# A change to a kernel

A Trainium2 kernel in raw Bass. Each change is traced through the code before it is run; then its result is given, and at the end why.

## The inputs

The reference program's inputs, by name, type and shape:

~~~text
L0_attn_hidden_states: float32 [4, 512, 512]
L0_attn_w_q_down: float32 [512, 192]
L0_attn_w_q_up_nope: float32 [192, 4096]
L0_attn_w_q_up_rope: float32 [192, 2048]
L0_attn_w_kv_down: float32 [512, 64]
L0_attn_w_k_rope: float32 [512, 64]
L0_attn_w_uk: float32 [4096, 64]
L0_attn_w_uv: float32 [4096, 64]
L0_attn_w_out: float32 [4096, 512]
L0_ffn_W_base: float32 [512, 512]
L0_ffn_b_base: float32 [512]
L0_ffn_lora_A: float32 [16, 8, 512]
L0_ffn_lora_B: float32 [16, 512, 8]
L0_ffn_router_W: float32 [16, 512]
L0_ffn_router_b: float32 [16]
L0_ffn_domain_prior: float32 [16]
L0_ffn_active: int32 [4]
~~~

## The kernel

This version passes the check below. Parts that the changes do not touch are left out, as marked.

~~~python
from contextlib import ExitStack
import numpy as np
import concourse.bass as bass
from concourse import mybir
F32 = mybir.dt.float32
F32R = mybir.dt.float32r
BF16 = mybir.dt.bfloat16
I32 = mybir.dt.int32
ALU = mybir.AluOpType
ACT = mybir.ActivationFunctionType
AX = mybir.AxisListType.X
P = 128
NB, S, D = 4, 512, 512
ST = S // P
KC = D // P
H = 32
QL, KVL, DN, DR, DV = 192, 64, 128, 64, 128
HD = KVL + DR
HALF = DR // 2
NE, R = 4, 8
NZ = NE * R
EPS_LN = 1e-5
EPS_PRIOR = 1e-12
LORA_SCALE = 16.0 / 8.0
SCORE_SCALE = float(np.float32(1.0) / np.sqrt(np.float32(DN + DR)))
MASKED = -1e30
PAIRS = H // 2
STEPS = 3 * ST
FIRST, DOWN = ST, 2 * ST
OH = D // 2
W0 = OH + NZ + NE
WB = W0 + OH
DC = QL + KVL + DR
UNITS = 5
BODY_PAIRS = 4
BODY = UNITS * BODY_PAIRS
BODIES = PAIRS // BODY_PAIRS
MEMBERS = (
# ... lines 39 to 44 left out
RING = 4
T_LAG = 3
PV_SLOT = {1: 0, 3: 1, 4: 2}
PV_GROUP = (0, 0, 1, 1, 2)
OUT_SLOT = {0: 0, 1: 1, 2: 2, 4: 3}
TAIL = UNITS + 1
ACT_BANKS = (0, 2, 4)
ACT_COPIES = (1, 1, 2, 2, 3)
DVE_COPIES = (0, 1, 1, 2, 2)
_INS = ["L0_attn_hidden_states", "L0_attn_w_q_down", "L0_attn_w_q_up_nope", "L0_attn_w_q_up_rope",
# ... lines 55 to 67 left out
def build(nc, hidden, w_q_down, w_q_up_nope, w_q_up_rope, w_kv_down, w_k_rope, w_uk, w_uv, w_out,
          W_base, b_base, lora_A, lora_B, router_W, router_b, domain_prior, active,
          rope_cos, rope_sin, out):
    with ExitStack() as ctx:
        def sem(name):
            return ctx.enter_context(nc.semaphore(name))
# ... lines 74 to 76 left out
        def place(name, shape, dt, at=None):
            size = int(np.prod(shape[1:])) * mybir.dt.size(dt)
            size = (size + 31) // 32 * 32
            where = cursor if at is None else at
            t = nc.alloc_sbuf_tensor_at(name, list(shape), dt, offset=where[0])
            where[0] += size
            assert where[0] <= sbuf_end, (name, where[0] - sbuf_end)
            return t
        wb_hi = place("wb_hi", [P, KC, WB], F32R)
        wb_lo = place("wb_lo", [P, KC, WB], F32R)
        lora_up = place("lora_up", [P, D], F32R)
        wd_hi = place("wd_hi", [P, KC, DC], F32R)
        wd_lo = place("wd_lo", [P, KC, DC], F32R)
        wq1_hi = place("wq1_hi", [P, H, HD], F32R)
        wq1_lo = place("wq1_lo", [P, H, HD], F32R)
        wq2 = place("wq2", [P, H, HD], F32R)
        x_sb = place("x_sb", [P, ST, D], F32)
# ... lines 94 to 98 left out
        cos_sb = place("cos_sb", [P, ST, HALF], F32)
        sin_sb = place("sin_sb", [P, ST, 2, HALF], F32)
        ident = place("ident", [P, P], F32)
# ... lines 102 to 104 left out
        def columns(at, n):
            return small[:, at:at + n]
# ... lines 107 to 113 left out
        region_a = [cursor[0]]
        wo_hi = place("wo_hi", [P, PAIRS, D], F32R)
        wo_lo = place("wo_lo", [P, PAIRS, D], F32R)
        region_b0 = cursor[0]
        nope_a = [place(f"nope_a{i}", [P, 4, DN], F32, region_a) for i in range(2)]
        nope_b = [place(f"nope_b{i}", [64, 4, DN], F32, region_a) for i in range(2)]
        nopeT_a = place("nopeT_a", [P, 4, P], F32, region_a)
        nopeT_b = place("nopeT_b", [P, 4, 2, 64], F32, region_a)
        uk_sb = place("uk_sb", [P, H, KVL], F32, region_a)
        rope_a = place("rope_a", [P, H, DR], F32, region_a)
        rope_bb = place("rope_bb", [P, H, DR], F32, region_a)
        rb = [region_b0]
        wbase_nat = place("wbase_nat", [P, KC, D], F32, rb)
        lora_nat = place("lora_nat", [NZ + NE, D], F32, rb)
        up_nat = place("up_nat", [P, KC, P], F32, rb)
        up_b = place("up_b", [P, KC, NE, R], F32, rb)
        down_nat = place("down_nat", [P, KC, DC], F32, rb)
# ... lines 131 to 162 left out
        Y = [ctx.enter_context(nc.psum_tensor(f"Y{i}", [P, 2, 512], F32)) for i in range(2)]
        XZ = [ctx.enter_context(nc.psum_tensor(f"XZ{i}", [P, 2, 512], F32)) for i in range(2)]
        X, Z = [xz[:, 0, :] for xz in XZ], [xz[:, 1, :] for xz in XZ]
        score_ps, probT_ps = X, Z
        o_ps, out_ps, q_ps, qT_ps = Y[0][:, 0, :], Y[0][:, 1, :], Y[1][:, 0, :], Y[1][:, 1, :]
        last_out_ps = (Y[0][:, 1, :], Y[1][:, 0, :], Y[1][:, 1, :], Y[0][:, 0, :])
        def f32(t):
            return t.bitcast(F32)
        active_in, x_in = sem("active_in"), [sem(f"x_in{t}") for t in range(ST)]
        tables_in, ffn_in, gather_in = sem("tables_in"), sem("ffn_in"), sem("gather_in")
        down_in, qside_in = sem("down_in"), sem("qside_in")
        nope_in = [sem(f"nope_in{i}") for i in range(2)]
        out_in = [sem(f"out_in{i}") for i in range(2)]
        ident_set, masks_set, up_zeroed = sem("ident_set"), sem("masks_set"), sem("up_zeroed")
        up_filled = sem("up_filled")
        ffnT_ps, ffn_hi, ffn_lo = sem("ffnT_ps"), sem("ffn_hi"), sem("ffn_lo")
        upT_ps, up_hi, up_lo = sem("upT_ps"), sem("up_hi"), sem("up_lo")
        prior_eps, prior_ln, prior_done = sem("prior_eps"), sem("prior_ln"), sem("prior_done")
        down_hi_set, rope_hi_set, prep_dve = sem("down_hi_set"), sem("rope_hi_set"), sem("prep_dve")
        nopeT_ps, nopeTa_set, nopeTb_set = sem("nopeT_ps"), sem("nopeTa_set"), sem("nopeTb_set")
        fold_ps, fold_hi, fold_lo = sem("fold_ps"), sem("fold_hi"), sem("fold_lo")
        outw_ps, outw_hi, outw_lo = sem("outw_ps"), sem("outw_hi"), sem("outw_lo")
        G4 = H // 4
        GATHERED = 5 * NE + 1
        def loop(eng, start, end):
            return nc.Fori(start, end, engines=(eng.engine,), hint_back_edge=True)
        def rounds(eng, n, body):
            body(0)
            with loop(eng, 1, n) as i:
                body(i)
        def first(i):
            return isinstance(i, int) and i == 0
        with nc.Block() as block:
            @block.sync
            def _(sp):
                sp.dma_start(active_sb[:], active.unsqueeze(0)).then_inc(active_in, 16)
                for t in range(ST):
                    sp.dma_start(x_sb[:, t, :], hidden[0, t * P:(t + 1) * P, :]).then_inc(x_in[t], 16)
                sp.dma_start(wbase_nat[:], W_base.rearrange("(c p) h -> p c h", p=P)).then_inc(ffn_in, 16)
                sp.dma_start(bias_nat[:], b_base.rearrange("(c p) -> p c", p=P),
                             allow_slow_non_contiguous=True).then_inc(gather_in, 16)
                sp.wait_ge(active_in, 16)
                for e in range(NE):
                    a = sp.value_load(active_sb[0:1, e:e + 1], min_val=0, max_val=lora_A.shape[0] - 1)
                    sp.dma_start(lora_nat[e * R:(e + 1) * R, :],
                                 lora_A[bass.ds(a, 1), :, :].rearrange("e r h -> (e r) h")).then_inc(gather_in, 16)
                    sp.dma_start(lora_nat[NZ + e:NZ + e + 1, :], router_W[bass.ds(a, 1), :]).then_inc(gather_in, 16)
                    sp.dma_start(up_b[:, :, e, :],
                                 lora_B[bass.ds(a, 1), :, :].rearrange("e (c p) r -> p (e c) r", p=P)
                                 ).then_inc(gather_in, 16)
                    sp.dma_start(router_row[:, e:e + 1],
                                 router_b[bass.ds(a, 1)].unsqueeze(0).broadcast_to([P, 1])).then_inc(gather_in, 16)
                    sp.dma_start(prior_raw[:, e:e + 1],
                                 domain_prior[bass.ds(a, 1)].unsqueeze(0).broadcast_to([P, 1])).then_inc(gather_in, 16)
                def load_nope(i):
                    for j in range(2):
                        g = 2 * i + j
                        if not first(i):
                            sp.wait_ge(nopeT_ps, g - 1)
                        cols = bass.ds(g * (4 * DN), 4 * DN)
                        sp.dma_start(nope_a[j][:], w_q_up_nope[0:P, cols]
                                     .rearrange("q (h d) -> q h d", d=DN)).then_inc(nope_in[j], 16)
                        sp.dma_start(nope_b[j][:], w_q_up_nope[P:QL, cols]
                                     .rearrange("q (h d) -> q h d", d=DN)).then_inc(nope_in[j], 16)
                rounds(sp, G4 // 2, load_nope)
                def load_out(i):
                    for j in range(2):
                        g = 2 * i + j
                        if not first(i):
                            sp.wait_ge(outw_ps, g - 1)
                        rows = bass.ds(g * (4 * DV), 4 * DV)
                        sp.dma_start(uv_nat[j][:], w_uv[rows, :]
                                     .rearrange("(h d) r -> d h r", d=DV)).then_inc(out_in[j], 16)
                        sp.dma_start(wout_nat[j][:], w_out[rows, :]
                                     .rearrange("(h d) o -> d h o", d=DV)).then_inc(out_in[j], 16)
                rounds(sp, G4 // 2, load_out)
            @block.gpsimd
            def _(pool):
                pool.memset(ident[:], 0.0).then_inc(ident_set, 1)
                pool.memset(causal[:], 0.0).then_inc(ident_set, 1)
                pool.memset(ones, 1.0)
                pool.memset(eps, EPS_LN)
                pool.memset(minus_half, -0.5)
                pool.memset(up_nat[:], 0.0).then_inc(up_zeroed, 1)
                pool.wait_ge(ident_set, 2)
                pool.affine_select(out=ident[:], in_=ident[:], compare_op=ALU.not_equal, fill=1.0, base=0,
                                   pattern=[[-1, P]], channel_multiplier=1).then_inc(ident_set, 1)
                pool.affine_select(out=causal[:], in_=causal[:], compare_op=ALU.is_ge, fill=MASKED, base=0,
                                   pattern=[[-1, P]], channel_multiplier=1).then_inc(masks_set, 1)
                pool.wait_ge(ident_set, 3)
                pool.tensor_copy(ident_bf[:], ident[:]).then_inc(masks_set, 1)
            @block.scalar
            def _(act):
                act.dma_start(cos_sb[:], rope_cos).then_inc(tables_in, 16)
                act.dma_start(sin_sb[:], rope_sin).then_inc(tables_in, 16)
                act.dma_start(down_nat[:, :, 0:QL], w_q_down.rearrange("(c p) n -> p c n", p=P)).then_inc(down_in, 16)
                act.dma_start(down_nat[:, :, QL:QL + KVL],
                              w_kv_down.rearrange("(c p) n -> p c n", p=P)).then_inc(down_in, 16)
                act.dma_start(down_nat[:, :, QL + KVL:DC],
                              w_k_rope.rearrange("(c p) n -> p c n", p=P)).then_inc(down_in, 16)
                act.dma_start(uk_sb[:], w_uk.rearrange("(h d) r -> d h r", d=DN)).then_inc(qside_in, 16)
                act.dma_start(rope_a[:], w_q_up_rope[0:P, :].rearrange("q (h d) -> q h d", d=DR)).then_inc(qside_in, 16)
                for j in range(2):
                    act.dma_start(rope_bb[64 * j:64 * j + 64, :, :],
                                  w_q_up_rope[P:QL, :].rearrange("q (h d) -> q h d", d=DR)).then_inc(qside_in, 16)
                for c in range(KC):
                    act.wait_ge(ffnT_ps, c + 1)
                    nc.scalar.activation(wb_hi[:, c, 0:OH], Y[c % 2][:, 0, 0:OH], ACT.Copy)
                    nc.scalar.activation(wb_hi[:, c, W0:WB], Y[c % 2][:, 0, OH:D], ACT.Copy)
                    nc.scalar.activation(wb_hi[:, c, OH:W0], Y[c % 2][:, 1, 0:NZ + NE], ACT.Copy).then_inc(ffn_hi, 1)
                act.wait_ge(upT_ps, 1)
                nc.scalar.activation(lora_up[:], Z[0][:], ACT.Copy).then_inc(up_hi, 1)
                act.wait_ge(down_in, 48)
                nc.scalar.activation(wd_hi[:], down_nat[:], ACT.Copy).then_inc(down_hi_set, 1)
                act.wait_ge(qside_in, 64)
                nc.scalar.activation(wq1_hi[:, :, KVL:HD], rope_a[:], ACT.Copy)
                nc.scalar.activation(wq2[:, :, KVL:HD], rope_bb[:], ACT.Copy).then_inc(rope_hi_set, 1)
                def query_hi(g):
                    act.wait_ge(nopeT_ps, g + 1)
                    nc.scalar.activation(nopeT_a[:], X[0][:].rearrange("p (h q) -> p h q", h=4),
                                         ACT.Copy).then_inc(nopeTa_set, 1)
                    act.wait_ge(fold_ps, g + 1)
                    nc.scalar.activation(wq1_hi[:, bass.ds(4 * g, 4), 0:KVL],
                                         Z[1][:, 0:256].rearrange("p (h r) -> p h r", h=4), ACT.Copy)
                    nc.scalar.activation(wq2[:, bass.ds(4 * g, 4), 0:KVL],
                                         Z[1][:, 256:512].rearrange("p (h r) -> p h r", h=4),
                                         ACT.Copy).then_inc(fold_hi, 1)
                rounds(act, G4, query_hi)
                act.wait_ge(fold_lo, G4)
                def output_hi(i):
                    for j in range(2):
                        act.wait_ge(outw_ps, 2 * i + j + 1)
                        nc.scalar.activation(wo_hi[:, bass.ds(4 * i + 2 * j, 2), :], Y[j][:],
                                             ACT.Copy).then_inc(outw_hi, 1)
                rounds(act, G4 // 2, output_hi)
                act.wait_ge(prior_eps, 1)
                nc.scalar.activation(prior_row, prior_raw[:], ACT.Ln).then_inc(prior_ln, 1)
            @block.tensor
            def _(pe):
                pe.wait_ge(ident_set, 3)
                pe.wait_ge(ffn_in, 16)
                pe.wait_ge(gather_in, 16 * GATHERED)
                for c in range(KC):
                    if c >= 2:
                        pe.wait_ge(ffn_hi, c - 1)
                        pe.wait_ge(ffn_lo, c - 1)
                    for o in range(KC):
                        nc.tensor.transpose(Y[c % 2][:, 0, o * P:(o + 1) * P],
                                            wbase_nat[:, o, c * P:(c + 1) * P], ident[:])
                    nc.tensor.transpose(Y[c % 2][:, 1, 0:NZ + NE], lora_nat[:, c * P:(c + 1) * P],
                                        ident[0:NZ + NE, 0:NZ + NE]).then_inc(ffnT_ps, 1)
                pe.wait_ge(up_filled, 1)
                for o in range(KC):
                    last = nc.tensor.transpose(Z[0][:, o * P:(o + 1) * P], up_nat[:, o, :], ident[:])
                last.then_inc(upT_ps, 1)
                pe.wait_ge(qside_in, 64)
                def fold_query(i):
                    for j in range(2):
                        g = 2 * i + j
                        pe.wait_ge(nope_in[j], 32 * (i + 1))
                        for h in range(4):
                            nc.tensor.transpose(X[0][:, h * P:(h + 1) * P], nope_a[j][:, h, :], ident[:])
                        for h in range(4):
                            last = nc.tensor.transpose(X[1][:, h * 64:(h + 1) * 64], nope_b[j][:, h, :],
                                                       ident[0:64, 0:64])
                        last.then_inc(nopeT_ps, 1)
                        pe.wait_ge(nopeTa_set, g + 1)
                        pe.wait_ge(nopeTb_set, g + 1)
                        if not (first(i) and j == 0):
                            pe.wait_ge(fold_hi, g)
                            pe.wait_ge(fold_lo, g)
                        for h in range(4):
                            uk = uk_sb[:, bass.ds(4 * g + h, 1), :].rearrange("p a r -> p (a r)")
                            nc.tensor.matmul(Z[1][:, h * KVL:(h + 1) * KVL], nopeT_a[:, h, :], uk,
                                             start=True, stop=True)
                            last = nc.tensor.matmul(Z[1][:, 256 + h * KVL:256 + (h + 1) * KVL],
                                                    nopeT_b[:, h, :, :].rearrange("p a q -> p (a q)"), uk,
                                                    start=True, stop=True)
                        last.then_inc(fold_ps, 1)
                rounds(pe, G4 // 2, fold_query)
                def fold_output(i):
                    for j in range(2):
                        g = 2 * i + j
                        pe.wait_ge(out_in[j], 32 * (i + 1))
                        if not first(i):
                            pe.wait_ge(outw_hi, g - 1)
                            pe.wait_ge(outw_lo, g - 1)
                        for h in range(4):
                            c = 64 * (h % 2)
                            last = nc.tensor.matmul(Y[j][c:c + 64, h // 2, :], uv_nat[j][:, h, :],
                                                    wout_nat[j][:, h, :], start=True, stop=True,
                                                    tile_position=(0, c))
                        last.then_inc(outw_ps, 1)
                rounds(pe, G4 // 2, fold_output)
            @block.vector
            def _(dve):
                nc.vector.memset(f32(cq_lo[64:P, 1, :]), 0.0)
                dve.wait_ge(gather_in, 16 * GATHERED)
                dve.wait_ge(up_zeroed, 1)
                for j in range(2):
                    nc.vector.tensor_copy(up_nat[:, :, 64 * j:64 * j + NZ], up_b[:].rearrange("p c e r -> p c (e r)"))
                    last = nc.vector.tensor_copy(up_nat[:, :, 64 * j + NZ:64 * j + NZ + 1], bias_nat[:].unsqueeze(2))
                last.then_inc(up_filled, 1)
                nc.vector.tensor_scalar(prior_raw[:], prior_raw[:], EPS_PRIOR, None, ALU.add).then_inc(prior_eps, 1)
                for c in range(KC):
                    dve.wait_ge(ffn_hi, c + 1)
                    nc.vector.tensor_tensor(wb_lo[:, c, 0:OH], Y[c % 2][:, 0, 0:OH], f32(wb_hi[:, c, 0:OH]), ALU.subtract)
                    nc.vector.tensor_tensor(wb_lo[:, c, W0:WB], Y[c % 2][:, 0, OH:D], f32(wb_hi[:, c, W0:WB]),
                                            ALU.subtract)
                    nc.vector.tensor_tensor(wb_lo[:, c, OH:W0], Y[c % 2][:, 1, 0:NZ + NE], f32(wb_hi[:, c, OH:W0]),
                                            ALU.subtract).then_inc(ffn_lo, 1)
                dve.wait_ge(up_hi, 1)
                nc.vector.tensor_tensor(lora_up[64:P, :], Z[0][64:P, :], f32(lora_up[64:P, :]),
                                        ALU.subtract).then_inc(up_lo, 1)
                dve.wait_ge(down_hi_set, 1)
                nc.vector.tensor_tensor(wd_lo[:], down_nat[:], f32(wd_hi[:]), ALU.subtract)
                dve.wait_ge(rope_hi_set, 1)
                nc.vector.tensor_tensor(wq1_lo[:, :, KVL:HD], rope_a[:], f32(wq1_hi[:, :, KVL:HD]), ALU.subtract)
                nc.vector.tensor_tensor(wq2[64:P, :, KVL:HD], rope_bb[64:P, :, :], f32(wq2[64:P, :, KVL:HD]), ALU.subtract)
                def query_lo(g):
                    dve.wait_ge(nopeT_ps, g + 1)
                    nc.vector.tensor_copy(nopeT_b[:], X[1][:, 0:256].rearrange("p (h q) -> p h q", h=4).unsqueeze(2)
                                          .broadcast_to([P, 4, 2, 64])).then_inc(nopeTb_set, 1)
                    dve.wait_ge(fold_hi, g + 1)
                    heads = bass.ds(4 * g, 4)
                    nc.vector.tensor_tensor(wq1_lo[:, heads, 0:KVL],
                                            Z[1][:, 0:256].rearrange("p (h r) -> p h r", h=4),
                                            f32(wq1_hi[:, heads, 0:KVL]), ALU.subtract)
                    nc.vector.tensor_tensor(wq2[64:P, heads, 0:KVL],
                                            Z[1][64:P, 256:512].rearrange("p (h r) -> p h r", h=4),
                                            f32(wq2[64:P, heads, 0:KVL]), ALU.subtract).then_inc(fold_lo, 1)
                rounds(dve, G4, query_lo)
                def output_lo(i):
                    for j in range(2):
                        dve.wait_ge(outw_hi, 2 * i + j + 1)
                        pairs = bass.ds(4 * i + 2 * j, 2)
                        nc.vector.tensor_tensor(wo_lo[:, pairs, :], Y[j][:], f32(wo_hi[:, pairs, :]),
                                                ALU.subtract).then_inc(outw_lo, 1)
                rounds(dve, G4 // 2, output_lo)
                dve.wait_ge(prior_ln, 1)
                nc.vector.tensor_tensor(prior_row, prior_row, router_row[:], ALU.add).then_inc(prior_done, 1)
# ... lines 404 to 423 left out
        def banks_of(s):
            if s >= DOWN:
                return (Y[0], XZ[1])[s % 2]
            return (XZ[1], Y[1], Y[0])[s % 3]
# ... lines 428 to 435 left out
        def known(g, u, least):
            return not isinstance(g, int) or BODY * g + u >= least
        def within(g, u, most):
            return not isinstance(g, int) or BODY * g + u <= most
        def output_index(g, p):
            return (BODY_PAIRS // 2) * g + (p - 3) // 2
        def copy_probT(eng, do, b, g, v):
            pair = 16 * b + BODY_PAIRS * g + v // UNITS
            eng.wait_ge(probT_done, 80 * b + BODY * g + v + 1)
            if known(g, v, RING):
                w = v - RING
                eng.wait_ge(pv_done, 3 * (16 * b + BODY_PAIRS * g + w // UNITS) + PV_GROUP[w % UNITS] + 1)
            if eng.engine == nc.scalar.engine:
                do.activation(probT[v % RING][:], probT_ps[v % 2][:], ACT.Copy).then_inc(probT_by_act, 1)
            else:
                do.tensor_copy(probT[v % RING][:], probT_ps[v % 2][:]).then_inc(probT_by_dve, 1)
        SLOTS = UNITS * PAIRS
        LAST_PAIR = PAIRS - 1
        with nc.Block() as block:
            @block.sync
            def _(sp):
                def sequence(b, last):
                    if not last:
                        sp.wait_ge(scores_ps, SLOTS * (b + 1))
                        for t in range(ST):
                            sp.dma_start(x_next[:, t, :], hidden[bass.ds(b + 1, 1), t * P:(t + 1) * P, :]
                                         .rearrange("a p d -> (a p) d")).then_inc(x_in[t], 16)
                    for t in range(ST):
                        sp.wait_ge(x_updated, 8 * b + 4 + t + 1)
                        sp.dma_start(out[bass.ds(b, 1), t * P:(t + 1) * P, :].rearrange("a p d -> (a p) d"),
                                     x_sb[:, t, :]).then_inc(x_out[t], 16)
                with loop(sp, 0, NB - 1) as b:
                    sequence(b, False)
                sequence(NB - 1, True)
                for t in range(ST):
                    sp.wait_ge(x_out[t], 16 * NB)
            @block.gpsimd
            def _(pool):
                def z_constants():
                    for i in range(2):
                        pad = ident[:, 0:2 * (63 - NZ)].rearrange("p (a z) -> p a z", a=2)
                        nc.gpsimd.tensor_tensor(za[i][:, :, NZ + 1:64], pad, pad, ALU.subtract)
                        nc.gpsimd.tensor_tensor(za[i][:, :, NZ], ones, ones, ALU.mult)
                        last = nc.gpsimd.tensor_tensor(zT_lo[i][:], ident[:], ident[:], ALU.subtract)
                    last.then_inc(z_static, 1)
                def rough_deviations(group, s, n):
                    pool.wait_ge(var_set, group + 1)
                    nc.gpsimd.tensor_tensor(var_eps[:, s:s + n], moments[:, s:s + n, 1],
                                            eps.broadcast_to([P, n]), ALU.add).then_inc(eps_added, 1)
                    pool.wait_ge(eps_added, group + 1)
                    nc.gpsimd.tensor_tensor(rough[:, s:s + n], var_eps[:, s:s + n],
                                            minus_half.broadcast_to([P, n]), ALU.pow).then_inc(rough_set, 1)
                def halves(b, n, half):
                    m = 32 * b + 2 * n + half
                    pool.wait_ge(q_rot_set, m + 1)
                    rot = q_tok[:, :, :, KVL:HD].rearrange("p t h (k f) -> p (t h) k f", k=2)
                    nc.gpsimd.tensor_tensor(rot, rot, q_sin[:, :, ::-1, :], ALU.add).then_inc(q_tok_set, 1)
                def steps(b, start, end):
                    group = GROUPS_0 + GROUPS * b
                    if end > FIRST:
                        rough_deviations(group if start == 0 else 0, FIRST, ST)
                    if start == 0:
                        pool.wait_ge(y_ps, 32 * b + 29)
                    z_constants()
                    if start == 0:
                        for i in range(2):
                            rough_deviations(group + (1 if end > FIRST else 0) + i, 2 * i, 2)
                    if end > DOWN:
                        for t in range(ST):
                            rough_deviations(group + 3 + t if start == 0 else 1 + t, DOWN + t, 1)
                        for half in range(2):
                            halves(b + 1, 0, half)
                def attend(b):
                    def work(g, u):
                        if within(g, u, SLOTS - 1):
                            n = 80 * b + BODY * g + u
                            pool.wait_ge(inv_sum_set, n + 1)
                            for m, (_, i, c) in enumerate(MEMBERS[u % UNITS]):
                                w = (i + 1) * P
                                last = nc.gpsimd.tensor_tensor(prob[u % RING][:, c:c + w], prob[u % RING][:, c:c + w],
                                                               inv_sum[:, u % RING, m:m + 1].broadcast_to([P, w]),
                                                               ALU.mult)
                            last.then_inc(prob_scaled, 1)
                        if u % UNITS in (0, 2) and within(g, u, UNITS * LAST_PAIR - 1):
                            halves(b, BODY_PAIRS * g + u // UNITS + 1, (u % UNITS) // 2)
                    attention((b, pool), work, 0)
                steps(-1, FIRST, STEPS)
                with loop(pool, 0, NB - 1) as b:
                    attend(b)
                    steps(b, 0, STEPS)
                attend(NB - 1)
                steps(NB - 1, 0, FIRST)
            @block.tensor
            def _(pe):
# ... lines 530 to 561 left out
                def transpose_z(b, s):
                    pe.wait_ge(za_set, 8 * b + 4 + s + 1)
                    nc.tensor.transpose(Z[0][:, 0:P], za[s % 2][:].rearrange("p a z -> p (a z)"),
                                        ident[:]).then_inc(zT_ps, 1)
                def lora(b, s):
                    f = 8 * b + 4 + s
# ... lines 568 to 650 left out
                def bank_copies(b, g, v):
                    pair = 16 * b + BODY_PAIRS * g + v // UNITS
                    return 3 * pair + ACT_COPIES[v % UNITS], 2 * pair + DVE_COPIES[v % UNITS]
# ... lines 654 to 730 left out
                def xT_high(b, s):
                    act.wait_ge(xT_ps, 12 * b + 8 + s + 1)
                    nc.scalar.activation(xT_hi[s % 2][:].rearrange("p c q -> p (c q)"), X[0],
                                         ACT.Copy).then_inc(xT_hi_set, 1)
                def z_high(b, s):
                    act.wait_ge(zT_ps, 8 * b + 4 + s + 1)
                    nc.scalar.activation(zT_hi[s % 2][:], Z[0][:, 0:P], ACT.Copy).then_inc(zT_hi_set, 1)
                def gate_exponentials(b, s):
                    act.wait_ge(max_set, 8 * b + 4 + s + 1)
                    nc.scalar.activation(logit_exp, logit, ACT.Exp, bias=neg_logit_max, scale=1.0,
                                         accum_out=logit_sum).then_inc(logit_exp_set, 1)
# ... lines 742 to 825 left out
                def source(b, s):
                    return x_next if FIRST <= s < DOWN and not first(b + 1) else x_sb
# ... lines 828 to 833 left out
                def row_moments(s):
                    return nc.vector.bn_aggr(moments[:, s, :], stats[:, s % ST, :])
# ... lines 836 to 994 left out
                def add_output(b, two, t, bank=out_ps):
                    dve.wait_ge(y_ps, 32 * b + 4 * two + t + 1)
                    nc.vector.tensor_tensor(x_sb[:, t, :], bank, x_sb[:, t, :], ALU.add).then_inc(y_added, 1)
# ... lines 998 to 1054 left out
def kernel(**inputs):
# ... lines 1056 to 1061 left out
    for name in _INS:
        a = _np.ascontiguousarray(inputs[name])
        arrays[f"in_{name}_dram"] = a
        args.append(nc.dram_tensor(f"in_{name}_dram", a.shape, _mybir.dt.from_np(a.dtype), kind="ExternalInput").ap())
    for name, a in zip(("rope_cos", "rope_sin"), rope_tables()):
        arrays[f"in_{name}_dram"] = a
        args.append(nc.dram_tensor(f"in_{name}_dram", a.shape, F32, kind="ExternalInput").ap())
    args.append(nc.dram_tensor("out_0_dram", (NB, S, D), F32, kind="ExternalOutput").ap())
# ... lines 1070 to 1073 left out
~~~

## The check

Each version is built for the chip and then run in the instruction-level simulator with its race detector on. The run must end, and the outputs must be finite and agree with the reference within bounds. A version can fail by a data race, a semaphore race, a deadlock, NaN or inf, wrong values, a read of memory that it has not written, or a refusal by the build. The simulator fills memory that was never written with NaN and refuses most reads of bytes that still belong to an earlier tile. The race detector takes semaphore waits and drains, with what follows from them, as order. Queue order serves between TensorE's matmuls and transposes, except in the row-tile case below; on another engine it does not order a compute instruction's write after an earlier compute instruction's read, whatever the distance. It also counts as data races, when nothing orders them, two engines on one PSUM bank and 32-partition quadrant, reads included; two matmuls from different row tiles of one tiling mode into one bank and quadrant; and two Pool instructions in which different Q7 cores both read or both write the same 16 partitions, the cores being counted from each operand's start partition. A wait on an engine's compute instruction covers its earlier compute instructions. Most reads of SBUF or PSUM bytes last written under another tensor's name are refused, padding included.

## Change 1, to the kernel above

~~~diff
--- before.py
+++ after.py
@@ -115,13 +115,14 @@
         wo_hi = place("wo_hi", [P, PAIRS, D], F32R)
         wo_lo = place("wo_lo", [P, PAIRS, D], F32R)
         region_b0 = cursor[0]
-        nope_a = [place(f"nope_a{i}", [P, 4, DN], F32, region_a) for i in range(2)]
-        nope_b = [place(f"nope_b{i}", [64, 4, DN], F32, region_a) for i in range(2)]
-        nopeT_a = place("nopeT_a", [P, 4, P], F32, region_a)
-        nopeT_b = place("nopeT_b", [P, 4, 2, 64], F32, region_a)
+        nope_a = place("nope_a", [P, H, DN], F32, region_a)
+        nope_b = place("nope_b", [64, H, DN], F32, region_a)
+        nopeT_a = [place(f"nopeT_a{i}", [P, 4, P], F32, region_a) for i in range(2)]
+        nopeT_b = [place(f"nopeT_b{i}", [P, 4, 2, 64], F32, region_a) for i in range(2)]
         uk_sb = place("uk_sb", [P, H, KVL], F32, region_a)
         rope_a = place("rope_a", [P, H, DR], F32, region_a)
         rope_bb = place("rope_bb", [P, H, DR], F32, region_a)
+        assert region_a[0] <= region_b0
         rb = [region_b0]
         wbase_nat = place("wbase_nat", [P, KC, D], F32, rb)
         lora_nat = place("lora_nat", [NZ + NE, D], F32, rb)
@@ -165,20 +166,23 @@
         X, Z = [xz[:, 0, :] for xz in XZ], [xz[:, 1, :] for xz in XZ]
         score_ps, probT_ps = X, Z
         o_ps, out_ps, q_ps, qT_ps = Y[0][:, 0, :], Y[0][:, 1, :], Y[1][:, 0, :], Y[1][:, 1, :]
+        weights_ps = (Z[0], Y[1][:, 1, :])
+        nopeTa_ps, nopeTb_ps, fold_banks = (X[0], Y[0][:, 0, :]), (X[1], Y[0][:, 1, :]), (Z[1], Y[1][:, 0, :])
         last_out_ps = (Y[0][:, 1, :], Y[1][:, 0, :], Y[1][:, 1, :], Y[0][:, 0, :])
         def f32(t):
             return t.bitcast(F32)
         active_in, x_in = sem("active_in"), [sem(f"x_in{t}") for t in range(ST)]
         tables_in, ffn_in, gather_in = sem("tables_in"), sem("ffn_in"), sem("gather_in")
-        down_in, qside_in = sem("down_in"), sem("qside_in")
+        down_in, rope_in, uk_in = sem("down_in"), sem("rope_in"), sem("uk_in")
         nope_in = [sem(f"nope_in{i}") for i in range(2)]
         out_in = [sem(f"out_in{i}") for i in range(2)]
         ident_set, masks_set, up_zeroed = sem("ident_set"), sem("masks_set"), sem("up_zeroed")
         up_filled = sem("up_filled")
-        ffnT_ps, ffn_hi, ffn_lo = sem("ffnT_ps"), sem("ffn_hi"), sem("ffn_lo")
+        baseT_ps, base_hi, base_lo = sem("baseT_ps"), sem("base_hi"), sem("base_lo")
+        loraT_ps, lora_hi_set, lora_lo_set = sem("loraT_ps"), sem("lora_hi_set"), sem("lora_lo_set")
         upT_ps, up_hi, up_lo = sem("upT_ps"), sem("up_hi"), sem("up_lo")
         prior_eps, prior_ln, prior_done = sem("prior_eps"), sem("prior_ln"), sem("prior_done")
-        down_hi_set, rope_hi_set, prep_dve = sem("down_hi_set"), sem("rope_hi_set"), sem("prep_dve")
+        down_hi_set, rope_hi_set, side_lo_set = sem("down_hi_set"), sem("rope_hi_set"), sem("side_lo_set")
         nopeT_ps, nopeTa_set, nopeTb_set = sem("nopeT_ps"), sem("nopeTa_set"), sem("nopeTb_set")
         fold_ps, fold_hi, fold_lo = sem("fold_ps"), sem("fold_hi"), sem("fold_lo")
         outw_ps, outw_hi, outw_lo = sem("outw_ps"), sem("outw_hi"), sem("outw_lo")
@@ -190,15 +194,20 @@
             body(0)
             with loop(eng, 1, n) as i:
                 body(i)
+        def pipelined(eng, opening, body):
+            opening()
+            body(0)
+            with loop(eng, 1, G4 // 2 - 1) as i:
+                body(i)
+            body(G4 // 2 - 1)
+        def final(g):
+            return isinstance(g, int) and g == G4 - 1
         def first(i):
             return isinstance(i, int) and i == 0
         with nc.Block() as block:
             @block.sync
             def _(sp):
                 sp.dma_start(active_sb[:], active.unsqueeze(0)).then_inc(active_in, 16)
-                for t in range(ST):
-                    sp.dma_start(x_sb[:, t, :], hidden[0, t * P:(t + 1) * P, :]).then_inc(x_in[t], 16)
-                sp.dma_start(wbase_nat[:], W_base.rearrange("(c p) h -> p c h", p=P)).then_inc(ffn_in, 16)
                 sp.dma_start(bias_nat[:], b_base.rearrange("(c p) -> p c", p=P),
                              allow_slow_non_contiguous=True).then_inc(gather_in, 16)
                 sp.wait_ge(active_in, 16)
@@ -214,17 +223,8 @@
                                  router_b[bass.ds(a, 1)].unsqueeze(0).broadcast_to([P, 1])).then_inc(gather_in, 16)
                     sp.dma_start(prior_raw[:, e:e + 1],
                                  domain_prior[bass.ds(a, 1)].unsqueeze(0).broadcast_to([P, 1])).then_inc(gather_in, 16)
-                def load_nope(i):
-                    for j in range(2):
-                        g = 2 * i + j
-                        if not first(i):
-                            sp.wait_ge(nopeT_ps, g - 1)
-                        cols = bass.ds(g * (4 * DN), 4 * DN)
-                        sp.dma_start(nope_a[j][:], w_q_up_nope[0:P, cols]
-                                     .rearrange("q (h d) -> q h d", d=DN)).then_inc(nope_in[j], 16)
-                        sp.dma_start(nope_b[j][:], w_q_up_nope[P:QL, cols]
-                                     .rearrange("q (h d) -> q h d", d=DN)).then_inc(nope_in[j], 16)
-                rounds(sp, G4 // 2, load_nope)
+                for t in range(ST):
+                    sp.dma_start(x_sb[:, t, :], hidden[0, t * P:(t + 1) * P, :]).then_inc(x_in[t], 16)
                 def load_out(i):
                     for j in range(2):
                         g = 2 * i + j
@@ -251,44 +251,64 @@
                                    pattern=[[-1, P]], channel_multiplier=1).then_inc(masks_set, 1)
                 pool.wait_ge(ident_set, 3)
                 pool.tensor_copy(ident_bf[:], ident[:]).then_inc(masks_set, 1)
+                pool.wait_ge(rope_hi_set, 1)
+                nc.gpsimd.tensor_tensor(wq1_lo[:, :, KVL:HD], rope_a[:], f32(wq1_hi[:, :, KVL:HD]),
+                                        ALU.subtract).then_inc(side_lo_set, 1)
+                pool.wait_ge(down_hi_set, 1)
+                nc.gpsimd.tensor_tensor(wd_lo[:], down_nat[:], f32(wd_hi[:]), ALU.subtract)
             @block.scalar
             def _(act):
-                act.dma_start(cos_sb[:], rope_cos).then_inc(tables_in, 16)
-                act.dma_start(sin_sb[:], rope_sin).then_inc(tables_in, 16)
+                act.dma_start(wbase_nat[:], W_base.rearrange("(c p) h -> p c h", p=P)).then_inc(ffn_in, 16)
+                act.dma_start(rope_a[:], w_q_up_rope[0:P, :].rearrange("q (h d) -> q h d", d=DR)).then_inc(rope_in, 16)
+                for j in range(2):
+                    act.dma_start(rope_bb[64 * j:64 * j + 64, :, :],
+                                  w_q_up_rope[P:QL, :].rearrange("q (h d) -> q h d", d=DR)).then_inc(rope_in, 16)
+                act.dma_start(uk_sb[:], w_uk.rearrange("(h d) r -> d h r", d=DN)).then_inc(uk_in, 16)
+                for half in range(2):
+                    heads, cols = slice(16 * half, 16 * half + 16), slice(16 * half * DN, 16 * (half + 1) * DN)
+                    act.dma_start(nope_a[:, heads, :], w_q_up_nope[0:P, cols]
+                                  .rearrange("q (h d) -> q h d", d=DN)).then_inc(nope_in[half], 16)
+                    act.dma_start(nope_b[:, heads, :], w_q_up_nope[P:QL, cols]
+                                  .rearrange("q (h d) -> q h d", d=DN)).then_inc(nope_in[half], 16)
                 act.dma_start(down_nat[:, :, 0:QL], w_q_down.rearrange("(c p) n -> p c n", p=P)).then_inc(down_in, 16)
                 act.dma_start(down_nat[:, :, QL:QL + KVL],
                               w_kv_down.rearrange("(c p) n -> p c n", p=P)).then_inc(down_in, 16)
                 act.dma_start(down_nat[:, :, QL + KVL:DC],
                               w_k_rope.rearrange("(c p) n -> p c n", p=P)).then_inc(down_in, 16)
-                act.dma_start(uk_sb[:], w_uk.rearrange("(h d) r -> d h r", d=DN)).then_inc(qside_in, 16)
-                act.dma_start(rope_a[:], w_q_up_rope[0:P, :].rearrange("q (h d) -> q h d", d=DR)).then_inc(qside_in, 16)
-                for j in range(2):
-                    act.dma_start(rope_bb[64 * j:64 * j + 64, :, :],
-                                  w_q_up_rope[P:QL, :].rearrange("q (h d) -> q h d", d=DR)).then_inc(qside_in, 16)
+                act.dma_start(cos_sb[:], rope_cos).then_inc(tables_in, 16)
+                act.dma_start(sin_sb[:], rope_sin).then_inc(tables_in, 16)
                 for c in range(KC):
-                    act.wait_ge(ffnT_ps, c + 1)
-                    nc.scalar.activation(wb_hi[:, c, 0:OH], Y[c % 2][:, 0, 0:OH], ACT.Copy)
-                    nc.scalar.activation(wb_hi[:, c, W0:WB], Y[c % 2][:, 0, OH:D], ACT.Copy)
-                    nc.scalar.activation(wb_hi[:, c, OH:W0], Y[c % 2][:, 1, 0:NZ + NE], ACT.Copy).then_inc(ffn_hi, 1)
-                act.wait_ge(upT_ps, 1)
-                nc.scalar.activation(lora_up[:], Z[0][:], ACT.Copy).then_inc(up_hi, 1)
+                    act.wait_ge(baseT_ps, c + 1)
+                    nc.scalar.activation(wb_hi[:, c, 0:OH], weights_ps[c % 2][:, 0:OH], ACT.Copy)
+                    nc.scalar.activation(wb_hi[:, c, W0:WB], weights_ps[c % 2][:, OH:D], ACT.Copy).then_inc(base_hi, 1)
+                act.wait_ge(rope_in, 48)
+                nc.scalar.activation(wq2[:, :, KVL:HD], rope_bb[:], ACT.Copy)
+                nc.scalar.activation(wq1_hi[:, :, KVL:HD], rope_a[:], ACT.Copy).then_inc(rope_hi_set, 1)
+                def nopeTa_copy(g, j):
+                    act.wait_ge(nopeT_ps, g + 1)
+                    nc.scalar.activation(nopeT_a[j][:], nopeTa_ps[j].rearrange("p (h q) -> p h q", h=4),
+                                         ACT.Copy).then_inc(nopeTa_set, 1)
+                def query_hi(i):
+                    for j in range(2):
+                        g = 2 * i + j
+                        if not final(g):
+                            nopeTa_copy(g + 1, 1 - j)
+                        act.wait_ge(fold_ps, g + 1)
+                        nc.scalar.activation(wq1_hi[:, bass.ds(4 * g, 4), 0:KVL],
+                                             fold_banks[j][:, 0:256].rearrange("p (h r) -> p h r", h=4), ACT.Copy)
+                        nc.scalar.activation(wq2[:, bass.ds(4 * g, 4), 0:KVL],
+                                             fold_banks[j][:, 256:512].rearrange("p (h r) -> p h r", h=4),
+                                             ACT.Copy).then_inc(fold_hi, 1)
+                pipelined(act, lambda: nopeTa_copy(0, 0), query_hi)
                 act.wait_ge(down_in, 48)
                 nc.scalar.activation(wd_hi[:], down_nat[:], ACT.Copy).then_inc(down_hi_set, 1)
-                act.wait_ge(qside_in, 64)
-                nc.scalar.activation(wq1_hi[:, :, KVL:HD], rope_a[:], ACT.Copy)
-                nc.scalar.activation(wq2[:, :, KVL:HD], rope_bb[:], ACT.Copy).then_inc(rope_hi_set, 1)
-                def query_hi(g):
-                    act.wait_ge(nopeT_ps, g + 1)
-                    nc.scalar.activation(nopeT_a[:], X[0][:].rearrange("p (h q) -> p h q", h=4),
-                                         ACT.Copy).then_inc(nopeTa_set, 1)
-                    act.wait_ge(fold_ps, g + 1)
-                    nc.scalar.activation(wq1_hi[:, bass.ds(4 * g, 4), 0:KVL],
-                                         Z[1][:, 0:256].rearrange("p (h r) -> p h r", h=4), ACT.Copy)
-                    nc.scalar.activation(wq2[:, bass.ds(4 * g, 4), 0:KVL],
-                                         Z[1][:, 256:512].rearrange("p (h r) -> p h r", h=4),
-                                         ACT.Copy).then_inc(fold_hi, 1)
-                rounds(act, G4, query_hi)
+                act.wait_ge(loraT_ps, 1)
+                nc.scalar.activation(wb_hi[:, :, OH:W0], weights_ps[1][:, 0:KC * (NZ + NE)].rearrange("p (c n) -> p c n", c=KC),
+                                     ACT.Copy).then_inc(lora_hi_set, 1)
+                act.wait_ge(upT_ps, 1)
+                nc.scalar.activation(lora_up[:], weights_ps[0], ACT.Copy).then_inc(up_hi, 1)
                 act.wait_ge(fold_lo, G4)
+                act.wait_ge(side_lo_set, 1)
                 def output_hi(i):
                     for j in range(2):
                         act.wait_ge(outw_ps, 2 * i + j + 1)
@@ -301,45 +321,58 @@
             def _(pe):
                 pe.wait_ge(ident_set, 3)
                 pe.wait_ge(ffn_in, 16)
-                pe.wait_ge(gather_in, 16 * GATHERED)
                 for c in range(KC):
                     if c >= 2:
-                        pe.wait_ge(ffn_hi, c - 1)
-                        pe.wait_ge(ffn_lo, c - 1)
+                        pe.wait_ge(base_hi, c - 1)
+                        pe.wait_ge(base_lo, c - 1)
                     for o in range(KC):
-                        nc.tensor.transpose(Y[c % 2][:, 0, o * P:(o + 1) * P],
-                                            wbase_nat[:, o, c * P:(c + 1) * P], ident[:])
-                    nc.tensor.transpose(Y[c % 2][:, 1, 0:NZ + NE], lora_nat[:, c * P:(c + 1) * P],
-                                        ident[0:NZ + NE, 0:NZ + NE]).then_inc(ffnT_ps, 1)
-                pe.wait_ge(up_filled, 1)
-                for o in range(KC):
-                    last = nc.tensor.transpose(Z[0][:, o * P:(o + 1) * P], up_nat[:, o, :], ident[:])
-                last.then_inc(upT_ps, 1)
-                pe.wait_ge(qside_in, 64)
+                        last = nc.tensor.transpose(weights_ps[c % 2][:, o * P:(o + 1) * P],
+                                                   wbase_nat[:, o, c * P:(c + 1) * P], ident[:])
+                    last.then_inc(baseT_ps, 1)
+                def transpose_nope(g, j):
+                    for h in range(4):
+                        nc.tensor.transpose(nopeTa_ps[j][:, h * P:(h + 1) * P],
+                                            nope_a[:, bass.ds(4 * g + h, 1), :].rearrange("p a d -> p (a d)"), ident[:])
+                    for h in range(4):
+                        last = nc.tensor.transpose(nopeTb_ps[j][:, h * 64:(h + 1) * 64],
+                                                   nope_b[:, bass.ds(4 * g + h, 1), :].rearrange("p a d -> p (a d)"),
+                                                   ident[0:64, 0:64])
+                    last.then_inc(nopeT_ps, 1)
                 def fold_query(i):
                     for j in range(2):
                         g = 2 * i + j
-                        pe.wait_ge(nope_in[j], 32 * (i + 1))
-                        for h in range(4):
-                            nc.tensor.transpose(X[0][:, h * P:(h + 1) * P], nope_a[j][:, h, :], ident[:])
-                        for h in range(4):
-                            last = nc.tensor.transpose(X[1][:, h * 64:(h + 1) * 64], nope_b[j][:, h, :],
-                                                       ident[0:64, 0:64])
-                        last.then_inc(nopeT_ps, 1)
+                        if not final(g):
+                            transpose_nope(g + 1, 1 - j)
                         pe.wait_ge(nopeTa_set, g + 1)
                         pe.wait_ge(nopeTb_set, g + 1)
-                        if not (first(i) and j == 0):
-                            pe.wait_ge(fold_hi, g)
-                            pe.wait_ge(fold_lo, g)
+                        if not first(i):
+                            pe.wait_ge(fold_hi, g - 1)
+                            pe.wait_ge(fold_lo, g - 1)
                         for h in range(4):
                             uk = uk_sb[:, bass.ds(4 * g + h, 1), :].rearrange("p a r -> p (a r)")
-                            nc.tensor.matmul(Z[1][:, h * KVL:(h + 1) * KVL], nopeT_a[:, h, :], uk,
+                            nc.tensor.matmul(fold_banks[j][:, h * KVL:(h + 1) * KVL], nopeT_a[j][:, h, :], uk,
                                              start=True, stop=True)
-                            last = nc.tensor.matmul(Z[1][:, 256 + h * KVL:256 + (h + 1) * KVL],
-                                                    nopeT_b[:, h, :, :].rearrange("p a q -> p (a q)"), uk,
+                            last = nc.tensor.matmul(fold_banks[j][:, 256 + h * KVL:256 + (h + 1) * KVL],
+                                                    nopeT_b[j][:, h, :, :].rearrange("p a q -> p (a q)"), uk,
                                                     start=True, stop=True)
                         last.then_inc(fold_ps, 1)
-                rounds(pe, G4 // 2, fold_query)
+                        if first(i) and j == 0:
+                            pe.wait_ge(nope_in[1], 32)
+                pe.wait_ge(uk_in, 16)
+                pe.wait_ge(nope_in[0], 32)
+                pipelined(pe, lambda: transpose_nope(0, 0), fold_query)
+                pe.wait_ge(gather_in, 16 * GATHERED)
+                pe.wait_ge(base_lo, KC)
+                for c in range(KC):
+                    last = nc.tensor.transpose(weights_ps[1][:, c * (NZ + NE):(c + 1) * (NZ + NE)],
+                                               lora_nat[:, c * P:(c + 1) * P], ident[0:NZ + NE, 0:NZ + NE])
+                last.then_inc(loraT_ps, 1)
+                pe.wait_ge(up_filled, 1)
+                for o in range(KC):
+                    last = nc.tensor.transpose(weights_ps[0][:, o * P:(o + 1) * P], up_nat[:, o, :], ident[:])
+                last.then_inc(upT_ps, 1)
+                pe.wait_ge(lora_lo_set, 1)
+                pe.wait_ge(fold_lo, G4)
                 def fold_output(i):
                     for j in range(2):
                         g = 2 * i + j
@@ -357,6 +390,32 @@
             @block.vector
             def _(dve):
                 nc.vector.memset(f32(cq_lo[64:P, 1, :]), 0.0)
+                for c in range(KC):
+                    dve.wait_ge(base_hi, c + 1)
+                    nc.vector.tensor_tensor(wb_lo[:, c, 0:OH], weights_ps[c % 2][:, 0:OH], f32(wb_hi[:, c, 0:OH]),
+                                            ALU.subtract)
+                    nc.vector.tensor_tensor(wb_lo[:, c, W0:WB], weights_ps[c % 2][:, OH:D], f32(wb_hi[:, c, W0:WB]),
+                                            ALU.subtract).then_inc(base_lo, 1)
+                dve.wait_ge(rope_hi_set, 1)
+                nc.vector.tensor_tensor(wq2[64:P, :, KVL:HD], rope_bb[64:P, :, :], f32(wq2[64:P, :, KVL:HD]), ALU.subtract)
+                def nopeTb_copy(g, j):
+                    dve.wait_ge(nopeT_ps, g + 1)
+                    nc.vector.tensor_copy(nopeT_b[j][:], nopeTb_ps[j][:, 0:256].rearrange("p (h q) -> p h q", h=4)
+                                          .unsqueeze(2).broadcast_to([P, 4, 2, 64])).then_inc(nopeTb_set, 1)
+                def query_lo(i):
+                    for j in range(2):
+                        g = 2 * i + j
+                        if not final(g):
+                            nopeTb_copy(g + 1, 1 - j)
+                        dve.wait_ge(fold_hi, g + 1)
+                        heads = bass.ds(4 * g, 4)
+                        nc.vector.tensor_tensor(wq1_lo[:, heads, 0:KVL],
+                                                fold_banks[j][:, 0:256].rearrange("p (h r) -> p h r", h=4),
+                                                f32(wq1_hi[:, heads, 0:KVL]), ALU.subtract)
+                        nc.vector.tensor_tensor(wq2[64:P, heads, 0:KVL],
+                                                fold_banks[j][64:P, 256:512].rearrange("p (h r) -> p h r", h=4),
+                                                f32(wq2[64:P, heads, 0:KVL]), ALU.subtract).then_inc(fold_lo, 1)
+                pipelined(dve, lambda: nopeTb_copy(0, 0), query_lo)
                 dve.wait_ge(gather_in, 16 * GATHERED)
                 dve.wait_ge(up_zeroed, 1)
                 for j in range(2):
@@ -364,34 +423,13 @@
                     last = nc.vector.tensor_copy(up_nat[:, :, 64 * j + NZ:64 * j + NZ + 1], bias_nat[:].unsqueeze(2))
                 last.then_inc(up_filled, 1)
                 nc.vector.tensor_scalar(prior_raw[:], prior_raw[:], EPS_PRIOR, None, ALU.add).then_inc(prior_eps, 1)
-                for c in range(KC):
-                    dve.wait_ge(ffn_hi, c + 1)
-                    nc.vector.tensor_tensor(wb_lo[:, c, 0:OH], Y[c % 2][:, 0, 0:OH], f32(wb_hi[:, c, 0:OH]), ALU.subtract)
-                    nc.vector.tensor_tensor(wb_lo[:, c, W0:WB], Y[c % 2][:, 0, OH:D], f32(wb_hi[:, c, W0:WB]),
-                                            ALU.subtract)
-                    nc.vector.tensor_tensor(wb_lo[:, c, OH:W0], Y[c % 2][:, 1, 0:NZ + NE], f32(wb_hi[:, c, OH:W0]),
-                                            ALU.subtract).then_inc(ffn_lo, 1)
+                dve.wait_ge(lora_hi_set, 1)
+                nc.vector.tensor_tensor(wb_lo[:, :, OH:W0], weights_ps[1][:, 0:KC * (NZ + NE)]
+                                        .rearrange("p (c n) -> p c n", c=KC), f32(wb_hi[:, :, OH:W0]),
+                                        ALU.subtract).then_inc(lora_lo_set, 1)
                 dve.wait_ge(up_hi, 1)
-                nc.vector.tensor_tensor(lora_up[64:P, :], Z[0][64:P, :], f32(lora_up[64:P, :]),
+                nc.vector.tensor_tensor(lora_up[64:P, :], weights_ps[0][64:P, :], f32(lora_up[64:P, :]),
                                         ALU.subtract).then_inc(up_lo, 1)
-                dve.wait_ge(down_hi_set, 1)
-                nc.vector.tensor_tensor(wd_lo[:], down_nat[:], f32(wd_hi[:]), ALU.subtract)
-                dve.wait_ge(rope_hi_set, 1)
-                nc.vector.tensor_tensor(wq1_lo[:, :, KVL:HD], rope_a[:], f32(wq1_hi[:, :, KVL:HD]), ALU.subtract)
-                nc.vector.tensor_tensor(wq2[64:P, :, KVL:HD], rope_bb[64:P, :, :], f32(wq2[64:P, :, KVL:HD]), ALU.subtract)
-                def query_lo(g):
-                    dve.wait_ge(nopeT_ps, g + 1)
-                    nc.vector.tensor_copy(nopeT_b[:], X[1][:, 0:256].rearrange("p (h q) -> p h q", h=4).unsqueeze(2)
-                                          .broadcast_to([P, 4, 2, 64])).then_inc(nopeTb_set, 1)
-                    dve.wait_ge(fold_hi, g + 1)
-                    heads = bass.ds(4 * g, 4)
-                    nc.vector.tensor_tensor(wq1_lo[:, heads, 0:KVL],
-                                            Z[1][:, 0:256].rearrange("p (h r) -> p h r", h=4),
-                                            f32(wq1_hi[:, heads, 0:KVL]), ALU.subtract)
-                    nc.vector.tensor_tensor(wq2[64:P, heads, 0:KVL],
-                                            Z[1][64:P, 256:512].rearrange("p (h r) -> p h r", h=4),
-                                            f32(wq2[64:P, heads, 0:KVL]), ALU.subtract).then_inc(fold_lo, 1)
-                rounds(dve, G4, query_lo)
                 def output_lo(i):
                     for j in range(2):
                         dve.wait_ge(outw_hi, 2 * i + j + 1)
~~~

### Trace

1. The hunks in order.
- Placement: `nope_a`/`nope_b` become whole-H tiles, `nopeT_a`/`nopeT_b` become pairs, and an assert is added.
- PSUM names: `weights_ps`, `nopeTa_ps`, `nopeTb_ps`, `fold_banks`.
- Semaphores: `qside_in` splits into `rope_in`/`uk_in`, `ffn*` into `base*`/`lora*`, and `side_lo_set` is new.
- Helpers: `pipelined`, `final`.
- SP: `load_nope` goes, `x_sb` loads move later, and `wbase_nat` leaves.
- Pool gains two subtracts, writing `wq1_lo` and `wd_lo`.
- ACT: DMAs are reordered, base copies use `weights_ps`, the fold is pipelined, and the lora and up copies move behind it.
- PE: base, then pipelined fold, then lora and up transposes, then the output fold.
- DVE follows the same order; two subtracts leave it.

2. Space in `region_a`, per partition. `nope_a` is 32·128·4 = 16384, and `nope_b` is also 16384. Two `nopeT_a` at 2048 give 4096, and two `nopeT_b` give 4096. `uk_sb`, `rope_a` and `rope_bb` are 8192 each, 24576 together. The total is 65536. `wo_hi` plus `wo_lo` is 2·16·512·4 = 65536, so `assert region_a[0] <= region_b0` holds with equality.

3. Banks. The base and lora work uses Z[0] and Y[1] bank 1. The transposes use X[0], Y[0] bank 0, X[1] and Y[0] bank 1. The fold uses Z[1] and Y[1] bank 0. These are eight distinct banks, so phases overlapping in time do not meet by layout.

4. Base phase. PE fills banks 0 and 1 for c=0,1. At c=2 it waits `base_hi`, `base_lo` >= 1, and at c=3 >= 2. ACT reads a bank, then increments `base_hi`; DVE reads after `base_hi >= c+1`. Each bank goes PE, ACT, DVE, PE. `ident_set` 3 and `ffn_in` 16 cover the inputs, the latter now incremented by the ACT queue's single DMA.

5. Can PE overwrite a transpose bank too early?
- Opening: `transpose_nope(0, 0)` writes X[0], X[1]; `nopeT_ps`=1.
- g=0: `transpose_nope(1, 1)` writes Y[0]; `nopeT_ps`=2. PE then waits both set semaphores >= 1 and folds into Z[1].
- g=1: `transpose_nope(2, 0)` rewrites X[0], X[1], whose copies were waited for at g=0. PE then waits >= 2 and folds into Y[1] bank 0.
- Middle, i=1, g=2: group 3 rewrites Y[0] after the wait for 2. `fold_hi`, `fold_lo` >= 1 free Z[1]. At g=3 the value is 2 and the bank is Y[1] bank 0.
- Last, i=3: g=6 transposes group 7; g=7 is `final` and transposes nothing.

The loop covers i=1,2, so groups 0 to 7 each occur once. The preceding trip's set waits close the question.

6. The `nopeT_a` and `nopeT_b` slots. ACT's `nopeTa_copy(g + 1, 1 - j)` overwrites the slot that fold g-1 read. It waits `nopeT_ps >= g+2`, incremented by transposes issued after fold g-1. The Trainium skill, TensorE page, says matmuls complete in program order, so that increment covers the fold reads. The DVE copy waits for the same value.

7. Does the pipeline lock up? ACT and DVE copy group g+1 before waiting for fold g. PE issues transposes of g+1 before waiting `nopeTa_set >= g+1`, and those need only the previous copies. PE at g needs `fold_hi`, `fold_lo` >= g-1. ACT reaches fold_hi(g-1) after copying group g-1, which was already transposed, so every wait points backward. `nope_in[1]` needs 32 from two DMAs, issued on ACT's queue before any ACT compute wait. It is waited after g=0, and heads 16 onward are first read by `transpose_nope(4, 0)` at g=3.

8. Fold banks. ACT reads after `fold_ps`, DVE after `fold_hi`, and PE returns after `fold_lo`, so no two engines share one at once. Half 0 covers heads 0-15, which is groups 0-3, and `nope_in[0]` 32 precedes them. `uk_in` 16 is one DMA; `rope_in` 48 is three.

9. After the fold. PE waits `gather_in` 336 = 16·21 and `base_lo` 4, which frees both weight banks. Lora transposes fill 4·36 = 144 columns of Y[1] bank 1. `up_filled` comes from DVE after its fold and its own `gather_in` and `up_zeroed` waits, none depending on `loraT_ps`. ACT meets `down_in` 48 (three DMAs), `loraT_ps`, then `upT_ps`. DVE takes `lora_hi_set`, then `up_hi`. The order is PE lora, DVE up_filled, PE up, ACT up; no cycle. The lora and nope_b transposes have small K but start at row 0, so no second row tile appears.

10. The output fold takes all of Y[0] and Y[1]. Y[0]'s last copies were waited in fold 7; Y[1] bank 0 needs `fold_lo` 8; bank 1 needs `lora_lo_set`. PE waits all of them. Z[0] may still be read by the DVE up subtract, but Y does not contain it.

11. Aliasing with `wo_hi`/`wo_lo`. `wo_hi` covers `nope_a`/`nope_b`, read only by PE before `outw_ps`. `wo_lo` covers `nopeT_*`, `uk_sb`, `rope_a` and `rope_bb`. Pool now reads `rope_a` late. ACT waits `side_lo_set` before `output_hi`, and DVE writes `wo_lo` only after `outw_hi`, which follows. DVE's own `rope_bb` read is covered through `fold_lo` 8, ACT, and back by `outw_hi`.

12. The Pool operands. Both subtracts have SBUF operands only, legal for GpSimd, starting at partition 0 with 128 partitions, so each core keeps its own 16. `rope_hi_set` sits on the `wq1_hi` copy, now after the `wq2` copy, so DVE's `wq2` subtract is covered too. Pool touches columns KVL:HD of `wq1_hi` and `wq1_lo` while ACT and DVE write 0:KVL; the bytes are disjoint.

13. `wd_lo` has no increment and is Pool's last instruction. Is it ordered before the next block reads it or reuses `down_nat`? The boundary code in lines 404 to 423 and the block exit are not printed. The printed second block has Pool write `zT_lo` in `steps(-1, FIRST, STEPS)` without a first-block wait beyond `var_set`, consistent with ordering at the boundary. No fault is established, but this stays a residual risk.

14. `load_out` at i=0 has no wait, and `load_nope` with its `nopeT_ps` waits formerly stood before it. The loads of `uv_nat` and `wout_nat` can now land during base work. Their placement is in left-out lines 131 to 162. If they have bytes of their own, nothing conflicts; no printed line shows an overlap. Reloads still wait `outw_ps >= g-1`.

15. Removed names: no printed remaining line uses `qside_in`, `prep_dve`, `ffnT_ps`, `ffn_hi` or `ffn_lo`. The new views keep their shapes: `wb_hi[:, :, OH:W0]` is [128,4,36] against 144 columns, and the `nope_a` slice flattens to [128,128], matching its transpose.

16. Weighing. The printed lines yield no certain fault. The riskiest visible new access is Pool's late read of `rope_a` under `wo_lo`, closed by `act.wait_ge(side_lo_set, 1)`. Remaining doubts are the unseen placement of `uv_nat` and `wout_nat` and the block boundary behind `wd_lo`; either would appear as a data race. The forecast is a pass.

Verdict before the run: it passes the check (chance of passing: 80 in 100).

### Result

The version was refused by the build.

~~~text
AssertionError: a register-held lhsT / LDWEIGHTS address is not supported with float32 operands
  line 363, in _: pipelined(pe, lambda: transpose_nope(0, 0), fold_query)
  line 201, in pipelined: body(i)
  line 345, in fold_query: transpose_nope(g + 1, 1 - j)
  line 334, in transpose_nope: nc.tensor.transpose(nopeTa_ps[j][:, h * P:(h + 1) * P],
~~~

## Trying a fix

The build refuses a register-held address for the stationary operand, lhsT, when operands are float32. A transpose computes `in.T @ identity`, so its input is that operand. `pipelined` calls `body(0)` with an integer, then `body(i)` inside `loop(eng, 1, G4 // 2 - 1)`; there `g` is held in a register, and `transpose_nope(g + 1, 1 - j)` slices `nope_a` by `bass.ds(4 * g + h, 1)`. The change set this off by making `nope_a` and `nope_b` whole-H tiles; the earlier slots `nope_a[j][:, h, :]` had fixed addresses. The `nope_b` transposes carry the same slip, while `uk` is a moving operand, register-held before too. A repair must give both transposes constant addresses. Unrolling `fold_query` on PE alone does that and keeps the whole tiles, half loads and two-slot pipeline; returning to slot buffers would undo them.

~~~diff
--- before.py
+++ after.py
@@ -361,5 +361,7 @@
                 pe.wait_ge(uk_in, 16)
                 pe.wait_ge(nope_in[0], 32)
-                pipelined(pe, lambda: transpose_nope(0, 0), fold_query)
+                transpose_nope(0, 0)
+                for i in range(G4 // 2):
+                    fold_query(i)
                 pe.wait_ge(gather_in, 16 * GATHERED)
                 pe.wait_ge(base_lo, KC)
~~~

With integer `i` from 0 to 3, every `nope_a`, `nope_b` and `uk_sb` slice on PE is constant. Groups 0 to 7 keep their order; `first` and `final` pick the same branches, and the wait and increment counts stay. ACT and DVE keep their loops against those counts. Unrolling adds only PE instructions. The build stopped before the vector block, so a hidden fault may remain there, or in the early `load_out` loads, whose placement is unprinted. A pass is likely. Chance of passing: 77 in 100.

The patched version failed with a data race.

~~~text
RaceCondition: Single-core race (core 0)
READ(cos_sb_63) without proper synchronization with prior op WRITE(cos_sb_63) that updates tables_in to 16, but this READ only waited on tables_in >= 0. The prior op is SDMA packets on HWDGE queue of Activation (qActDynamicHW) engines 0,1,2,3,4,5,6,7,8,9,10,11,12,13,14,15 (#12 on engine 0).
Prior Instruction I-318 : ACT DMACopy out=[dt.float32@cos_sb_63_set:[[128, 128], [1, 128]]] in=[dt.float32@in_rope_cos_dram_set:[[128, 128], [1, 128]]] queue=qActDynamicHW mode=Copy oob_is_err=True cce_op=AluOpType.bypass single_packet=False ant_dge_precooked=True  update:S[tables_in]+=16
Current Instruction I-8923 : DVE TensorTensor wait:S[down_ps]>=1 out=[dt.float32@down0_105_set+320:[[384, 128], [1, 64]]] in=[dt.float32@Y0_set+256:[[1024, 128], [1, 64]], dt.float32@cos_sb_63_set:[[128, 128], [0, 2], [1, 32]]] op=AluOpType.mult 
~~~

### A second try, on top of the first

The first try's fault is gone: the build passed, and a fault it hid now shows. The message pairs the `cos_sb` load (I-318, `tables_in` to 16) with a DVE multiply reading `cos_sb` (I-8923), whose order carries only `tables_in >= 0`. No printed line waits on `tables_in`. Before the change the two table loads led ACT's queue, and ACT then waited for later loads there, `down_in` 48 and `qside_in` 64; likely that stood in for a wait. The change issues both tables last on that queue, so no later load's wait can cover them. A repair must wait for the full 32, as `cos_sb` and `sin_sb` add 16 each. DVE can do so after `output_lo`, before its last first-block instruction, so the new load order stays. `sin_sb` has the same gap.

~~~diff
--- before.py
+++ after.py
@@ -440,4 +440,5 @@
                                                 ALU.subtract).then_inc(outw_lo, 1)
                 rounds(dve, G4 // 2, output_lo)
+                dve.wait_ge(tables_in, 32)
                 dve.wait_ge(prior_ln, 1)
                 nc.vector.tensor_tensor(prior_row, prior_row, router_row[:], ALU.add).then_inc(prior_done, 1)
~~~

The wait counts both table loads in full, stands before every second-block DVE read, and cannot lock up, because ACT issues the loads before any of its waits. Readers of the tables on another engine would need the block boundary or DVE's later results to carry it. The run already got past the build and into the down projection, which speaks for the weight phase; the moved `x_sb` loads and unprinted placements remain smaller risks. Chance of passing: 86 in 100.

The patched version passed the check.

The run confirms both repairs together for the check; neither was shown sufficient alone, and nothing was run on a chip. The patch cures both faults. It gives up PE's register loop for the query fold, and DVE's printed prior addition now waits for both table loads. The message names only `cos_sb`; that `sin_sb` had the same gap is read from its load, which moved along and counts on the same semaphore, while its readers are in left-out lines. That waits on later loads ordered the tables before the change is inferred from the printed order of ACT's queue, and no message shows it. The second try's "must wait for the full 32" is too strict: the kernel before the change passes with no printed wait on `tables_in`, so a wait on a load issued later on the same queue over the same engines could also serve. "Last first-block instruction" means the last printed one; lines 404 to 423 are left out.

## Why change 1 failed

The Trainium skill, TensorE page, gives a transpose as `out = in.T @ identity`, so its data is the stationary operand. Before the change the register offset sat in the DMA's slice of `w_q_up_nope`, and the transposes read `nope_a[j][:, h, :]` at fixed addresses.

For the tables the rule is that a DMA's data counts as landed only once its full semaphore count is waited for, or a later count that is ordered after it. The Trainium skill, DMA page, says that the semaphore write lands only after every earlier write from that engine. A wait on a later load on the same queue over the same engines can therefore cover an earlier load, but never one issued after it.

On a chip. The build refuses this version, so no program exists and nothing reaches a chip.

The trace in hindsight. Steps 5 and 15 missed the refusal. Step 5 wrote "The loop covers i=1,2" but tracked only banks and counts, not that `i` is a register there. Step 15 wrote "the `nope_a` slice flattens to [128,128], matching its transpose", so the shape was tested and the kind of address was not. In the printed PE loops of the old kernel the only register-indexed operand was `uk`, the third argument of `matmul`. That contrast was the sign to question; the exact refusal is stated only by the message.

The race was missed as well. Step 1 noted "DMAs are reordered", and steps 4, 7, 8 and 9 matched the waits of other moved loads, but none asked which wait covers `tables_in`. No printed line waits on it, and the diff moved its two loads from the front of ACT's queue to the end, which was enough to raise the doubt. The left-out lines kept it from being settled by reading. Step 16 named other residual doubts, and neither of them came true.

To carry over. When a DMA-staged tile is replaced by a whole tensor indexed inside a register loop, check which matmul or transpose operand inherits the register offset: this builder refuses it on a float32 stationary operand, which includes the data of a transpose. When DMAs are reordered on a queue, find for each moved load the wait that covers it, since a wait on a later load may have been its only protection.
